# A change to a kernel

A Trainium2 kernel in raw Bass. Each change is traced through the code before it is run; then its result is given, and at the end why.

## The kernel

This version passes the check below. Parts that the changes do not touch are left out, as marked.

~~~python
import math
import numpy as np
import concourse.bass as bass
from concourse import mybir
from contextlib import ExitStack
F32 = mybir.dt.float32
ALU = mybir.AluOpType
ACT = mybir.ActivationFunctionType
X_AXIS = mybir.AxisListType.X
P = 128
BATCH, SEQ, DIM = 4, 512, 128
TOKENS = BATCH * SEQ
TILES = TOKENS // P
GROUPS = 4
GROUP = TOKENS // GROUPS
TPG = TILES // GROUPS
# ... lines 17 to 19 left out
LEAD = 2
# ... lines 21 to 32 left out
        self.tensor, self.floats, self.at = tensor, floats, 0
    def reset(self, at=0):
        self.at = at
    def take(self, *shape, parts=P):
        n = int(np.prod(shape))
        assert self.at + n <= self.floats, (self.at, n)
        view = self.tensor[0:parts, self.at:self.at + n]
        self.at += n
        if len(shape) == 2:
            view = view.rearrange("p (a b) -> p a b", a=shape[0])
        elif len(shape) == 3:
            view = view.rearrange("p (a b c) -> p a b c", a=shape[0], b=shape[1])
        elif len(shape) == 4:
            view = view.rearrange("p (a b c d) -> p a b c d", a=shape[0], b=shape[1], c=shape[2])
        return view
# ... lines 48 to 60 left out
        self.ps = ctx.enter_context(nc.psum_tensor("ps", [P, 8, 512], F32))
        self.sems, self.blocks = {}, 0
    def sem(self, name):
        if name not in self.sems:
            self.sems[name] = self.ctx.enter_context(self.nc.semaphore(name))
        return self.sems[name]
def bc(ap, n):
    return ap.unsqueeze(2).broadcast_to([ap.shape[0], ap.shape[1], n])
def hold(k, eng, name, value):
    eng.wait_ge(k.sem(name), value)
    eng.sem_inc(k.sem("holds"), 1)
def use_table(k, a, function):
    a.activation(k.spare[:, :], k.ident[:, 0:1], function)
# ... lines 74 to 102 left out
def transpose_act(k, a, n, dst, gain=None, shift=None):
    for g in range(GROUPS):
        a.wait_ge(k.sem("ln_transposed"), n * GROUPS + g + 1)
        to = dst[:, g * GROUP:(g + 1) * GROUP]
        if gain is None:
            a.activation(to, k.ps[:, g, :], ACT.Copy).then_inc(k.sem("xT_ready"), 1)
        else:
            a.activation(to, k.ps[:, g, :], ACT.Identity, bias=shift, scale=gain).then_inc(k.sem("xT_ready"), 1)
# ... lines 111 to 152 left out
def gates_out_act(k, a, n, rows, chunks, dram_count, pairs_before):
    a.wait_ge(k.sem("gates_turned"), n + 1)
    a.activation(rows, k.ps[:, 5, 0:chunks * P], ACT.Copy).then_inc(k.sem("gate_rows"), 1)
# ... lines 156 to 238 left out
def relu_moe_act(k, a, m, n, ln):
# ... lines 240 to 243 left out
    a.activation(b["logits"], b["logits"], ACT.Exp).then_inc(k.sem("gate_exp"), 1)
    gates_out_act(k, a, k.gate_stores[m], b["rows"], 1, None, None)
    base = n * E0 * STEPS0
    with a.Fori(0, E0 // 2) as i:
        for s in range(2):
            at = base + i * (2 * STEPS0) + s * STEPS0
            a.wait_ge(k.sem("moe0_hidden"), at + LEAD)
            for step in range(STEPS0):
# ... lines 252 to 255 left out
                a.activation(b["relu"][:, step % 4, :], k.ps[:, 4 + step % 4, :], ACT.Relu,
                             bias=b["w"][:, s, 2 * F0 + c:2 * F0 + c + 1]).then_inc(k.sem("moe0_relu"), 1)
    a.wait_ge(k.sem("moe0_down"), LEAD + base + E0 * STEPS0)
    add_back_act(k, a, k.back_calls[m], b["yT"], 0.5)
def relu_moe_dve(k, v, m, n, ln):
# ... lines 261 to 268 left out
    v.tensor_reduce(b["sum"], b["logits"], X_AXIS, ALU.add)
# ... lines 270 to 276 left out
    with v.Fori(0, E0 // 2) as i:
# ... lines 278 to 292 left out
HEAD_RUNS = BATCH * HEADS
KTILES = SEQ // P
SPAN = SEQ + KTILES * P - P
class Attention:
    def __init__(self, name, blocks, width, causal=False, bias=False):
        self.name, self.blocks, self.width, self.causal, self.bias = name, blocks, width, causal, bias
        self.heads = P // width
        self.hold = min(self.heads, 4)
        self.steps = self.hold * KTILES
        self.rounds = self.heads // self.hold
A0 = Attention("a0", 8, HD0)
A1 = Attention("a1", 1, HD1, bias=True)
A3 = Attention("a3", 1, HD1, causal=True)
def attention_layout(k, c):
# ... lines 307 to 310 left out
    b["mask"] = a.take(c.heads)
    b["q"], b["k"] = a.take(TOKENS), a.take(TOKENS)
    b["v"] = a.take(TILES, P)
    b["qm"] = a.take(c.hold, SEQ)
    b["p"] = a.take(2, SEQ)
    b["pT"] = a.take(2, SEQ)
    b["negmax"], b["sum"] = a.take(c.steps), a.take(c.steps)
# ... lines 318 to 320 left out
    if c.bias:
        b["s"] = a.take(2, SEQ)
        b["toeplitz"] = a.take(c.hold, SPAN)
# ... lines 324 to 331 left out
    else:
        b["attT"] = a.take(TOKENS)
# ... lines 334 to 336 left out
def attention_sync(k, sp, m, n, ln, c):
# ... lines 338 to 341 left out
    sp.dma_start(b["mask"], k.ins[c.name + "_mask"]).then_inc(ready, 16)
# ... lines 343 to 346 left out
    def load(i):
        sp.dma_start(b["w"], w[bass.ds(i, 1), :, :].rearrange("a p c -> (a p) c")).then_inc(weights, 16)
    load(0)
    if c.blocks > 1:
        with sp.Fori(0, c.blocks - 1) as i:
            sp.wait_ge(k.sem("v_projected"), (wb + 1) * GROUPS + i * GROUPS)
            load(i + 1)
    if c.bias:
# ... lines 355 to 362 left out
        shifted = bass.AP(tensor=k.rel_dram.tensor, offset=k.rel_dram.offset + P - 1,
# ... lines 364 to 366 left out
        with sp.Fori(0, BATCH) as bt:
            with sp.Fori(0, c.rounds) as r:
                for s in range(c.hold):
                    sp.wait_ge(k.sem("toeplitz_used"), bt * c.heads + r * c.hold + (s + 1))
                    src = k.toeplitz_dram[bass.ds(r * c.hold + s, 1), :, :].rearrange("h p m -> (h p) m")
                    sp.dma_start(b["toeplitz"][:, s, :], src).then_inc(k.sem(f"toeplitz{s}"), 16)
def attention_loops(eng, c, head0, block_of_heads, begin, iteration):
    if c.blocks > 1:
        with eng.Fori(0, c.blocks) as blk:
            head = head0 + blk * (BATCH * c.heads)
            block_of_heads(blk)
            begin(head, 0)
            with eng.Fori(0, BATCH - 1) as bt:
                iteration(head0 + blk * (BATCH * c.heads) + bt * c.heads, bt, 0, False)
            iteration(head + (BATCH - 1) * c.heads, BATCH - 1, 0, True)
    else:
        block_of_heads(0)
        with eng.Fori(0, BATCH) as bt:
            head = head0 + bt * c.heads
            begin(head, bt)
            with eng.Fori(0, c.rounds - 1) as r:
                iteration(head0 + bt * c.heads + r * c.hold, bt, r, False)
            iteration(head + (c.rounds - 1) * c.hold, bt, c.rounds - 1, True)
def attention_pe(k, pe, m, n, ln, c):
    b = attention_layout(k, c)
    head0, wb = k.att_calls[m] * HEAD_RUNS, k.att_blocks[m]
    pe.wait_ge(k.sem("ln_done"), ln + (2 if c.bias else 1))
    transpose_pe(k, pe, ln, k.xn)
    pe.wait_ge(k.sem("xT_ready"), (k.xt_calls[m] + 1) * GROUPS)
    if c.bias:
# ... lines 397 to 402 left out
    pe.wait_ge(k.sem(c.name + "_loaded"), 16 * (6 if c.bias else 3))
    def block_of_heads(blk):
        pe.wait_ge(k.sem("att_w"), 16 * (wb + 1) + 16 * blk)
        pe.wait_ge(k.sem("heads_done"), LEAD + head0 + blk * (BATCH * c.heads))
# ... lines 407 to 419 left out
        hold(k, pe, "v_ready", GROUPS * (wb + 1) + GROUPS * blk)
    def scores(head, bt, step):
        s, j = divmod(step % c.steps, KTILES)
        at = head * KTILES
        if j == 0:
            pe.wait_ge(k.sem("queries_masked"), head + (step // KTILES + 1))
        if c.bias:
            pe.wait_ge(k.sem("maxima"), at + (step - 1 + LEAD))
        else:
            pe.wait_ge(k.sem("probs"), at + (step - 1 + LEAD))
        cols = (j + 1) * P if c.causal else SEQ
        o = pe.matmul(k.ps[:, step % 2, 0:cols], b["qm"][:, s, j * P:(j + 1) * P],
                      b["k"][:, bass.ds(bt * SEQ, cols)], start=True, stop=not c.causal)
        if c.causal:
            o = pe.matmul(k.ps[:, step % 2, j * P:(j + 1) * P], k.ident[:, :], b["tri"],
                          start=False, stop=True)
        o.then_inc(k.sem("scores"), 1)
    def iteration(head, bt, r, last):
        at = head * KTILES
# ... lines 439 to 446 left out
        def values(step):
            s, j = divmod(step, KTILES)
            tiles = j + 1 if c.causal else KTILES
            pe.wait_ge(k.sem("probs_copied"), at + (step + 1 + LEAD))
            if j == 0:
                pe.wait_ge(k.sem("heads_done"), head + (s - 1 + LEAD))
            for t in range(tiles):
                o = pe.matmul(k.ps[:, 4 + s % 2, j * c.width:(j + 1) * c.width],
                              b["pT"][:, step % 2, t * P:(t + 1) * P],
                              b["v"].rearrange("p t d -> p (t d)")
                              [:, bass.ds(bt * SEQ + r * (c.hold * c.width) + (t * P + s * c.width), c.width)],
                              start=(t == 0), stop=(t == tiles - 1))
            o.then_inc(k.sem("values"), 1)
        for step in range(c.steps):
            turn(step)
            if step + 2 < c.steps:
                scores(head, bt, step + 2)
            elif not last:
                scores(head, bt + (1 if c.rounds == 1 else 0), step + 2)
            if step >= 1:
                values(step - 1)
        values(c.steps - 1)
    def begin(head, bt):
        scores(head, bt, 0)
        scores(head, bt, 1)
    attention_loops(pe, c, head0, block_of_heads, begin, iteration)
    pe.wait_ge(k.sem("heads_done"), LEAD + head0 + HEAD_RUNS)
    if c.blocks > 1:
        with pe.Fori(0, TILES // 2) as i:
# ... lines 476 to 503 left out
def attention_act(k, a, m, n, ln, c):
# ... lines 505 to 507 left out
    if c.bias:
# ... lines 509 to 512 left out
        a.activation(b["rel"].rearrange("h (a b) -> h a b", a=2), k.ps[0:HEADS, 6:8, :], ACT.Copy)\
# ... lines 514 to 516 left out
    def block_of_heads(blk):
        a.wait_ge(k.sem("heads_done"), LEAD + head0 + blk * (BATCH * c.heads))
        for g in range(GROUPS):
            for half, dst in enumerate((b["q"], b["k"])):
                a.wait_ge(k.sem("qk_projected"), 8 * wb + 2 * g + half + 1 + 8 * blk)
                to, src = dst[:, g * GROUP:(g + 1) * GROUP], k.ps[:, 4 * half + g, :]
                if c.bias:
                    o = a.activation(to, src, ACT.Identity, bias=b["vec"][:, 2 + half:3 + half])
                else:
                    o = a.activation(to, src, ACT.Copy)
                o.then_inc(k.sem("qk_ready"), 1)
    def iteration(head, bt, r, last):
        at = head * KTILES
        for step in range(c.steps):
            cols = (step % KTILES + 1) * P if c.causal else SEQ
            a.wait_ge(k.sem("maxima"), at + (step + 1 + LEAD))
            a.wait_ge(k.sem("probs_turned"), at + (step - 1 + LEAD))
            src = b["s"][:, step % 2, :] if c.bias else k.ps[:, step % 2, 0:cols]
            a.activation(b["p"][:, step % 2, 0:cols], src, ACT.Exp, bias=b["negmax"][:, step:step + 1],
                         scale=-1.0 if c.bias else 1.0, accum_out=b["sum"][:, step:step + 1])\
                .then_inc(k.sem("probs"), 1)
    attention_loops(a, c, head0, block_of_heads, lambda head, bt: None, iteration)
    a.wait_ge(k.sem("heads_done"), LEAD + head0 + HEAD_RUNS)
    if c.blocks > 1:
        with a.Fori(0, TILES // 2) as i:
            for s in range(2):
                a.wait_ge(k.sem("gelu_turned"), LEAD + i * 4)
                a.activation(b["gelu"][:, s, :], b["att"][:, bass.ds(i * 2 + s, 1), :].rearrange("p a c -> p (a c)"),
                             ACT.Gelu).then_inc(k.sem("att_gelu"), 1)
            for s in range(2):
                for h in range(2):
# ... lines 548 to 550 left out
                    a.activation(b["gT"][:, s, h * 512:(h + 1) * 512], k.ps[:, 2 * s + h, :], ACT.Copy)\
                        .then_inc(k.sem("gelu_copied"), 1)
    else:
        for g in range(GROUPS):
            a.wait_ge(k.sem("att_turned"), (n + k.flat_calls[m]) * GROUPS + g + 1)
            a.activation(b["attT"][:, g * GROUP:(g + 1) * GROUP], k.ps[:, g, :], ACT.Copy)\
                .then_inc(k.sem("att_copied"), 1)
def attention_dve(k, v, m, n, ln, c):
# ... lines 559 to 561 left out
    if c.bias:
        norm_dve(k, v, ln + 1, k.xn[:, :, :], k.xn[:, :, :], b["sq"])
    v.wait_ge(k.sem(c.name + "_loaded"), 16 * (6 if c.bias else 3))
    def block_of_heads(blk):
        for g in range(GROUPS):
            v.wait_ge(k.sem("v_projected"), GROUPS * wb + g + 1 + GROUPS * blk)
            to, src = b["v"][:, g * TPG:(g + 1) * TPG, :], k.ps[:, g, :].rearrange("p (a b) -> p a b", a=TPG)
            if c.bias:
# ... lines 570 to 573 left out
        hold(k, v, "qk_ready", 8 * (wb + 1) + 8 * blk)
    def mask(head, bt, r, s):
        if s >= c.hold:
            v.wait_ge(k.sem("scores"), head * KTILES + ((s - c.hold + 1) * KTILES + LEAD))
        v.tensor_scalar(b["qm"][:, s % c.hold, :], b["q"][:, bass.ds(bt * SEQ, SEQ)],
                        b["mask"][:, bass.ds(r * c.hold + s % c.hold, 1)], None, ALU.mult)\
            .then_inc(k.sem("queries_masked"), 1)
    def maximum(head, step):
        at = head * KTILES
        s, j = divmod(step % c.steps, KTILES)
        cols = (j + 1) * P if c.causal else SEQ
        negmax = b["negmax"][:, step % c.steps:step % c.steps + 1]
        if c.bias:
            if j == 0:
                v.wait_ge(k.sem(f"toeplitz{s}"), head * (16 // c.hold) + (16 - head0 * (16 // c.hold)
                                                                     + (16 if step >= c.steps else 0)))
            v.wait_ge(k.sem("probs"), at + (step - 1 + LEAD))
            hold(k, v, "scores", at + (step + 1 + LEAD))
            v.tensor_tensor_reduce(b["s"][:, step % 2, :], k.ps[:, step % 2, :],
                                   b["toeplitz"][:, s, 384 - j * P:384 - j * P + SEQ], -1.0, 3.0e38,
                                   ALU.add, ALU.min, negmax).then_inc(k.sem("maxima"), 1)
# ... lines 595 to 597 left out
        else:
            v.wait_ge(k.sem("scores"), at + (step + 1 + LEAD))
            v.tensor_reduce(negmax, k.ps[:, step % 2, 0:cols], X_AXIS, ALU.max, negate=True)\
                .then_inc(k.sem("maxima"), 1)
    blocks_loop = {}
    def iteration(head, bt, r, last):
        at = head * KTILES
        def copy(step):
            cols = (step % KTILES + 1) * P if c.causal else SEQ
            v.wait_ge(k.sem("values"), at + (step - 1 + LEAD))
            v.wait_ge(k.sem("probs_turned"), at + (step + 1 + LEAD))
            v.tensor_copy(b["pT"][:, step % 2, 0:cols], k.ps[:, 2 + step % 2, 0:cols])\
                .then_inc(k.sem("probs_copied"), 1)
        def finish(s):
            total = b["sum"][:, KTILES * s:KTILES * s + KTILES]
            v.wait_ge(k.sem("values"), at + (KTILES * (s + 1) + LEAD))
            v.reciprocal(total, total)
            v.drain()
            col = r * (c.hold * c.width) + s * c.width
            if c.blocks > 1:
                col = blocks_loop["blk"] * P + col
            out = b["att"][:, bass.ds(bt * KTILES, KTILES), bass.ds(col, c.width)]
            v.tensor_tensor(out, k.ps[:, 4 + s % 2, 0:KTILES * c.width].rearrange("p (a b) -> p a b", a=KTILES),
                            bc(total, c.width), ALU.mult).then_inc(k.sem("heads_done"), 1)
        for step in range(c.steps):
            copy(step)
            s, j = divmod(step, KTILES)
            if not last and j == KTILES - 3 and s:
                mask(head, bt + 1 if c.rounds == 1 else bt, r if c.rounds == 1 else r + 1, c.hold + s - 1)
            if step + 2 < c.steps or not last:
                maximum(head, step + 2)
            if j == 1 and s:
                finish(s - 1)
        if not last:
            mask(head, bt + 1 if c.rounds == 1 else bt, r if c.rounds == 1 else r + 1, 2 * c.hold - 1)
        finish(c.hold - 1)
    def begin(head, bt):
        for s in range(c.hold):
            mask(head, bt, 0, s)
        maximum(head, 0)
        maximum(head, 1)
# ... lines 639 to 641 left out
    if c.bias:
        v.sem_inc(k.sem("toeplitz_used"), c.hold)
    attention_loops(v, c, head0, first_block, begin, iteration)
    if c.blocks > 1:
        v.tensor_tensor(k.x[:, :, :], k.x[:, :, :], k.xn[:, :, :], ALU.add)
        with v.Fori(0, TILES // 2) as i:
            for s in range(2):
                xt = k.x[:, bass.ds(i * 2 + s, 1), :].rearrange("p a d -> p (a d)")
# ... lines 650 to 654 left out
    else:
        if c.bias:
# ... lines 657 to 663 left out
def lay_out_attention(a, i):
    import numpy as _np
    c, f = _np.ascontiguousarray, _np.float32
    feature = _np.arange(P)
    for at, n in ((A0, "a0"), (A1, "a1"), (A3, "a3")):
        a[n + "_mask"] = c((feature[:, None] // at.width == _np.arange(at.heads)[None, :]).astype(f)
                           * f(1.0 / math.sqrt(at.width)))
# ... lines 671 to 682 left out
    pos = _np.arange(-(SEQ - 1), SEQ, dtype=f)[:, None]
    div = _np.exp(_np.arange(0, HD1, 2, dtype=f) * f(-math.log(10000.0) / HD1)).astype(f)
# ... lines 685 to 692 left out
def swiglu_layout(k):
# ... lines 694 to 703 left out
    b["hT"] = a.take(TOKENS)
# ... lines 705 to 719 left out
def swiglu_sync(k, sp, m, n, ln):
# ... lines 721 to 726 left out
    def load(s, e):
        sp.dma_start(b["w"][:, s, :], k.ins["l2_w"][bass.ds(e, 1), :, :].rearrange("a p c -> (a p) c"))\
            .then_inc(k.sem(f"moe2_w{s}"), 16)
        sp.dma_start(b["enorm"][:, s, :], k.ins["l2_enorm"][bass.ds(e, 1), :].rearrange("a c -> (a c)")
# ... lines 731 to 733 left out
    with sp.Fori(0, E2 // 2 - 1) as i:
# ... lines 735 to 737 left out
def swiglu_pairs(eng, body):
    body(0, 0, True)
    body(1, 1, False)
    with eng.Fori(1, E2 // 2) as i:
# ... lines 742 to 803 left out
def swiglu_act(k, a, m, n, ln):
# ... lines 805 to 812 left out
    a.activation(b["g"], b["l"], ACT.Exp).then_inc(k.sem("pair_exp"), 1)
# ... lines 814 to 832 left out
def swiglu_dve(k, v, m, n, ln):
# ... lines 834 to 848 left out
    for r, mask in enumerate(("mask1", "mask2")):
        v.tensor_tensor(b["pick"], b["logits"], b[mask], ALU.mult)
# ... lines 851 to 870 left out
    def output_norm(ee, e, s):
# ... lines 872 to 878 left out
        v.tensor_tensor(b["factor"], b["factor"], b["gates"][:, bass.ds(e - 1, 1), :].rearrange("p a t -> p (a t)"),
# ... lines 880 to 925 left out
def small_layout(k):
# ... lines 927 to 929 left out
    b["yT"] = a.take(TOKENS)
# ... lines 931 to 934 left out
    for name in ("logits", "cur", "mask", "chosen", "probs"):
        b[name] = a.take(TILES, E3)
    b["gates"] = a.take(E3, TILES)
    b["best"], b["top"], b["sum"] = a.take(TILES), a.take(TILES), a.take(TILES)
# ... lines 939 to 941 left out
    b["gb"] = a.take(2, TOKENS)
# ... lines 943 to 946 left out
def small_sync(k, sp, m, n, ln):
# ... lines 948 to 955 left out
    def load(s, pair):
        got = k.sem(f"moe3_w{s}")
        sp.dma_start(b["w"][:, s, :], k.ins["l3_w"][bass.ds(pair + 1, 1), :, :].rearrange("a p c -> (a p) c"))\
            .then_inc(got, 16)
        for h in range(2):
            row = k.gates_dram[bass.ds(pair * (2 * TILES) + h * TILES, TILES), :].rearrange("t p -> (t p)")
# ... lines 962 to 964 left out
    with sp.Fori(0, E3 // 4 - 1) as i:
# ... lines 966 to 968 left out
def small_units(eng, body):
    body(0, 1)
    with eng.Fori(0, E3 // 4) as i:
# ... lines 972 to 989 left out
        at = (n * UNITS + unit) * GROUPS
# ... lines 991 to 1013 left out
def small_act(k, a, m, n, ln):
# ... lines 1015 to 1018 left out
    a.activation(b["probs"], b["probs"], ACT.Exp).then_inc(k.sem("moe3_exp"), 1)
    gates_out_act(k, a, k.gate_stores[m], b["rows"], 4, None, None)
    def body(unit, units, i=None):
        at = (n * UNITS + unit) * GROUPS
# ... lines 1023 to 1032 left out
def small_dve(k, v, m, n, ln):
# ... lines 1034 to 1042 left out
    for r in range(TOP3):
        first_of_largest(k, v, b["cur"], b["best"], b["mask"], b["rank"], b["top"])
# ... lines 1045 to 1047 left out
        v.tensor_tensor(b["chosen"], b["chosen"], b["mask"], ALU.add)
        if r < TOP3 - 1:
            v.scalar_tensor_tensor(b["cur"], b["mask"], NEG, b["cur"], ALU.mult, ALU.add)
# ... lines 1051 to 1053 left out
    v.tensor_reduce(b["sum"], b["probs"], X_AXIS, ALU.add)
    v.drain()
    v.reciprocal(b["sum"], b["sum"])
    v.drain()
    v.tensor_tensor(b["probs"], b["probs"], bc(b["sum"], E3), ALU.mult)
# ... lines 1059 to 1061 left out
    v.tensor_reduce(b["sum"], b["probs"], X_AXIS, ALU.add)
    v.drain()
    v.reciprocal(b["sum"], b["sum"])
    v.drain()
    v.tensor_tensor(b["probs"], b["probs"], bc(b["sum"], E3), ALU.mult)
    v.wait_ge(k.sem("places_ready"), n + 1)
    v.tensor_scalar(b["mask"], k.ps[:, 5, :].rearrange("p (t e) -> p t e", t=TILES), float(CAPACITY), None, ALU.is_lt)
    v.drain()
    v.tensor_tensor(b["gates"].rearrange("p e t -> p t e"), b["probs"], b["mask"], ALU.mult)\
        .then_inc(k.sem("gates_ready"), 1)
    def body(unit, units, i=None):
        at = (n * UNITS + unit) * GROUPS
# ... lines 1074 to 1092 left out
def lay_out_small(a, i):
    import numpy as _np
    c, f = _np.ascontiguousarray, _np.float32
    feature = _np.arange(P)
# ... lines 1097 to 1109 left out
TWO_PI = 2.0 * math.pi
# ... lines 1111 to 1114 left out
LN2_2 = math.log(2.0) - LN2_1
ROUNDER = 12582912.0
EXP_TERMS = 8
def s4d_layout(k):
# ... lines 1119 to 1145 left out
    b["bias"] = a.take(P)
# ... lines 1147 to 1151 left out
    b["yT"] = a.take(TOKENS)
# ... lines 1153 to 1155 left out
def s4d_sync(k, sp, m, n, ln):
# ... lines 1157 to 1166 left out
    sp.dma_start(b["bias"], k.ins["s4_bias"].partition_broadcast(P)).then_inc(k.sem("s4_weights"), 16)
# ... lines 1168 to 1173 left out
def s4d_pe(k, pe, m, n, ln):
    b = s4d_layout(k)
    iters = P // CHUNK4
    with pe.Fori(0, iters) as i:
        pe.wait_ge(k.sem("s4_staged"), i + 1)
        hold(k, pe, "s4_kernel", LEAD + i)
# ... lines 1180 to 1185 left out
    for half in range(2):
# ... lines 1187 to 1197 left out
        for half in range(2):
# ... lines 1199 to 1215 left out
def s4d_act(k, a, m, n, ln):
    b = s4d_layout(k)
    a.wait_ge(k.sem("s4_exponents"), 1)
    a.activation(b["mag1"], b["zr"], ACT.Exp).then_inc(k.sem("s4_magnitudes"), 1)
    a.activation(b["magr"], b["magr"], ACT.Exp).then_inc(k.sem("s4_magnitudes"), 1)
    a.activation(b["magq"], b["magq"], ACT.Exp).then_inc(k.sem("s4_magnitudes"), 1)
# ... lines 1222 to 1226 left out
    a.activation(b["kf"].rearrange("p (h f) d -> p h (f d)", h=2), k.ps[:, 4:6, :], ACT.Copy)\
        .then_inc(k.sem("s4_kernel_copied"), 1)
    yg = b["yg"].rearrange("p (b t) d -> p b t d", t=4)
    for t in range(4):
        a.wait_ge(k.sem("s4_convolved"), t + 1)
        a.activation(yg[:, :, t, :], k.ps[:, 4 + t, :].rearrange("p (b d) -> p b d", b=BATCH), ACT.Gelu)\
            .then_inc(k.sem("s4_gelu"), 1)
    transpose_act(k, a, k.xt_calls[m], b["yT"])
def s4d_dve(k, v, m, n, ln):
# ... lines 1236 to 1245 left out
    ts(j, y, 1.0 / math.log(2.0), ROUNDER, T.mult, T.add)
# ... lines 1247 to 1251 left out
    ts(b["ex"], r, 1.0 / math.factorial(EXP_TERMS), 1.0 / math.factorial(EXP_TERMS - 1), T.mult, T.add)
    for term in range(EXP_TERMS - 2, -1, -1):
        tt(b["ex"], b["ex"], r, T.mult)
        ts(b["ex"], b["ex"], 1.0 / math.factorial(term), None, T.add, ALU.bypass)
# ... lines 1256 to 1280 left out
    angle(b["unit"][:, 0, :], b["zi"], scratch[:, 0:P], 0.25, math.pi / 2)
# ... lines 1282 to 1314 left out
    with v.Fori(0, P // CHUNK4) as i:
        v.tensor_copy(b["sr"][:, 0, :], fr[:, bass.ts(i, CHUNK4 * RSTEP)])
        v.tensor_copy(b["sq_"][:, 0, :], fq[:, bass.ts(i, CHUNK4 * QSTEPS)])
# ... lines 1318 to 1320 left out
        v.tensor_copy(b["k32"][:, :, bass.ts(i, CHUNK4)].rearrange("r q d -> r d q"),
# ... lines 1322 to 1326 left out
    p1, p2 = (b[p].rearrange("p (b d) -> p b d", b=BATCH) for p in ("p1", "p2"))
    for f in range(4):
        v.wait_ge(k.sem("s4_spectrum"), f + 1)
        xr, xi = (k.ps[:, 2 * (f % 2) + h, :].rearrange("p (b d) -> p b d", b=BATCH) for h in range(2))
        kr, ki = (kf[:, 4 * h + f, :].unsqueeze(1).broadcast_to([P, BATCH, P]) for h in range(2))
        yr, yi = (b["y"][:, 4 * h + f, :].rearrange("p (b d) -> p b d", b=BATCH) for h in range(2))
# ... lines 1333 to 1343 left out
    v.tensor_tensor(k.x[:, :, :], k.x[:, :, :], b["bias"].unsqueeze(1).broadcast_to([P, TILES, P]), T.add)
# ... lines 1345 to 1350 left out
def lay_out_s4d(a, i):
# ... lines 1352 to 1356 left out
    a["s4_steps"] = _np.concatenate([_np.arange(RSTEP), RSTEP * _np.arange(QSTEPS)]).astype(f)
    turns = _np.repeat(_np.array([[0.25, 0.25, 0.5], [0.0, 0.5, 0.75]]), N2, axis=0)
    a["s4_shifts"] = c(_np.concatenate([turns, turns * TWO_PI], axis=1).astype(f))
    steps, freq = _np.arange(SEQ), _np.arange(SEQ)
    angle = ((2 * freq[None, :] + 1) * steps[:, None] % (4 * SEQ)) * (TWO_PI / (4 * SEQ))
    both = _np.concatenate([_np.cos(angle), -_np.sin(angle)], axis=1)
    a["dft_forward"] = c(both.reshape(4, P, 2 * SEQ).transpose(1, 0, 2).astype(f))
    a["dft_back"] = c((both.T / SEQ).reshape(8, P, SEQ).transpose(1, 0, 2).astype(f))
    a["s4_w"], a["s4_bias"] = c(i["L2_attn_W"].T), i["L2_attn_b"]
HEADSL, HDL, WINDOW = 8, 64, 64
INNER = HEADSL * HDL
PAIRS = HEADSL // 2
LAYERS = 2
# ... lines 1370 to 1376 stand in the diff
    a.reset()
    b = {}
    b["y"] = a.take(TILES, P)
    b["wqkv"] = a.take(3, INNER)
    b["wo"] = a.take(PAIRS, P)
    b["w1"] = a.take(2, CH, P)
    b["w2"] = a.take(CH, P)
# ... lines 1384 to 1390 stand in the diff
    b["qT"] = a.take(PAIRS, TOKENS)
    b["kT"] = a.take(PAIRS, P + TOKENS)
    b["v"] = a.take(1 + TILES, INNER)
    temp = a.at
    b["hs"] = a.take(TPG, P)
    b["qk"] = a.take(TPG, 2 * INNER)
    b["qsq"] = a.take(2, 2 * INNER)
    b["norms"] = a.take(2, 2 * HEADSL)
    b["swp"] = a.take(2 * INNER)
# ... lines 1400 to 1406 stand in the diff
    b["sum"] = a.take(2, HEADSL)
    b["o"] = a.take(2, INNER)
    b["oT"] = a.take(2, INNER)
    a.reset(temp)
    b["sq"] = a.take(TILES, P)
    b["ge"] = a.take(2, GROUP)
    b["hid"] = a.take(2, CH, GROUP)
    return b
def local_sync(k, sp, m, n, ln):
# ... lines 1416 to 1418 left out
    sp.dma_start(b["mask"], k.ins["lf_mask"]).then_inc(once, 16)
# ... lines 1420 to 1423 left out
    for layer in range(LAYERS):
        ll = n * LAYERS + layer
        w, w_ffn = k.sem("lf_weights"), k.sem("lf_ffn_weights")
        if layer:
            sp.wait_ge(k.sem("lf_layer_done"), ll)
        sp.dma_start(b["wqkv"], k.ins["lf_wqkv"][layer, :, :]).then_inc(w, 16)
        sp.dma_start(b["scales"], k.ins["lf_scales"][layer, :].partition_broadcast(P)).then_inc(w, 16)
        sp.dma_start(b["wo"], k.ins["lf_wo"][layer, :, :]).then_inc(w_ffn, 16)
# ... lines 1432 to 1435 left out
        for part in range(2):
            sp.wait_ge(k.sem("lf_y_ready"), 2 * ll + part + 1)
            moved = k.sem("lf_shifted")
            sp.dma_start(k.xn[1:P, :, high], b["y"][0:P - 1, :, high]).then_inc(moved, 16)
            for bt in range(BATCH):
                t = bt * TPG
                sp.dma_start(k.xn[0:1, t + 1:t + TPG, high], b["y"][P - 1:P, t:t + TPG - 1, high]).then_inc(moved, 16)
def sequences(eng, sequence):
    with eng.Fori(0, BATCH - 1) as bt:
        sequence(bt, False)
    sequence(BATCH - 1, True)
SHIFTS = 16 * (1 + BATCH)
def local_pe(k, pe, m, n, ln):
    b = local_layout(k)
    for layer in range(LAYERS):
        ll = n * LAYERS + layer
        pe.wait_ge(k.sem("lf_halves_joined"), 2 * ll + 1)
        pe.wait_ge(k.sem("lf_shifted"), SHIFTS * (2 * ll + 1))
        transpose_pe(k, pe, 0, k.xn)
        pe.wait_ge(k.sem("xT_ready"), (k.xt_calls[m] + 2 * layer + 1) * GROUPS)
        pe.wait_ge(k.sem("lf_weights"), 32 * (ll + 1))
# ... lines 1457 to 1463 left out
        def sequence(bt, last):
            tile = ll * TILES + bt * TPG
            for t in range(TPG):
                if t + 3 < TPG or not last:
                    project(tile, t + 3)
                pe.wait_ge(k.sem("lf_rotated"), tile + (t + 1 + LEAD))
                pe.wait_ge(k.sem("lf_keys"), tile + (t + LEAD))
                for c in range(2 * PAIRS):
                    o = pe.transpose(k.ps[:, 6 + c // PAIRS, c % PAIRS * P:(c % PAIRS + 1) * P],
                                     b["qr"][:, t % 2, c * P:(c + 1) * P], k.ident[:, :])
                o.then_inc(k.sem("lf_turned"), 1)
        for t in range(3):
            project(ll * TILES, t)
# ... lines 1477 to 1499 stand in the diff
                pe.wait_ge(k.sem("lf_probs_copied_dve"), at + (u + LEAD))
                for c in range(8):
                    o = pe.transpose(k.ps[:, 4 + c // 4, c % 4 * P:(c % 4 + 1) * P],
                                     b["p"][:, u % 2, c // 2, c % 2 * P:(c % 2 + 1) * P], k.ident[:, :])
                o.then_inc(k.sem("lf_probs_turned"), 1)
            def values(u):
                t = u // 2
# ... lines 1507 to 1520 stand in the diff
                pe.wait_ge(k.sem("lf_out"), tile + (t + 1 + LEAD))
                pe.wait_ge(k.sem("lf_out_copied"), tile + (t + LEAD))
                for c in range(PAIRS):
                    o = pe.transpose(k.ps[:, 7, c * P:(c + 1) * P], b["o"][:, t % 2, c * P:(c + 1) * P], k.ident[:, :])
# ... lines 1525 to 1546 stand in the diff
        with pe.Fori(0, GROUPS // 2) as i:
            at = ll * GROUPS * CH + i * (2 * CH)
            group = ll * GROUPS + i * 2
            def up(step):
                g, c = divmod(step, CH)
                if step >= 2:
                    pe.wait_ge(k.sem("lf_hidden"), at + (step - 1 + LEAD))
                for half in range(2):
                    o = pe.matmul(k.ps[:, 2 * (step % 2) + half, :], b["w1"][:, half, c, :],
                                  k.xT[:, bass.ds(i * (2 * GROUP) + g * GROUP, GROUP)], start=True, stop=True)
# ... lines 1557 to 1570 left out
def local_act(k, a, m, n, ln):
    b = local_layout(k)
    norm_act(k, a, ln, k.xn[:, :, :], b["sq"])
    for layer in range(LAYERS):
        ll = n * LAYERS + layer
# ... lines 1576 to 1578 left out
        use_table(k, a, ACT.Sqrt)
        def keep(bt, tile, t):
# ... lines 1581 to 1586 left out
            a.activation(b["qk"][:, t % TPG, :].rearrange("p (a b) -> p a b", a=2), qk, ACT.Copy)
            a.activation(b["v"].rearrange("p t d -> p (t d)")[:, bass.ds(bt * (TPG * INNER) + (t + 1) * INNER, INNER)],
                         k.ps[:, 3 * (t % 2) + 2, :], ACT.Copy).then_inc(k.sem("lf_squared"), 1)
# ... lines 1590 to 1592 left out
        def sequence(bt, last):
            tile = ll * TILES + bt * TPG
            for t in range(TPG):
                if t + 2 < TPG or not last:
                    keep(bt, tile, t + 2)
                if t + 1 < TPG or not last:
                    lengths(tile, t + 1)
                a.wait_ge(k.sem("lf_turned"), tile + (t + 1 + LEAD))
                for half, (dst, first) in enumerate((("qT", 0), ("kT", P))):
                    o = a.activation(b[dst][:, :, bass.ds(bt * SEQ + (t * P + first), P)],
                                     k.ps[:, 6 + half, :].rearrange("p (a b) -> p a b", a=PAIRS), ACT.Copy)
                o.then_inc(k.sem("lf_keys"), 1)
        keep(0, ll * TILES, 0)
        keep(0, ll * TILES, 1)
# ... lines 1607 to 1640 stand in the diff
        with a.Fori(0, GROUPS // 2) as i:
            at = ll * GROUPS * CH + i * (2 * CH)
            a.wait_ge(k.sem("lf_hidden"), at + LEAD)
            for step in range(2 * CH):
                c = step % CH
                a.wait_ge(k.sem("lf_up"), at + (step + 1))
                if step >= 2:
                    a.wait_ge(k.sem("lf_hidden"), at + (step - 1 + LEAD))
                a.activation(b["ge"][:, step % 2, :], k.ps[:, 2 * (step % 2) + 1, :], ACT.Gelu,
                             bias=b["vec"][:, 2 + CH + c:3 + CH + c]).then_inc(k.sem("lf_gelu"), 1)
def local_dve(k, v, m, n, ln):
# ... lines 1652 to 1658 left out
    v.memset(b["kT"][:, :, 0:P], 0.0)
# ... lines 1660 to 1663 left out
    for layer in range(LAYERS):
        ll = n * LAYERS + layer
        v.tensor_copy(k.xn[:, :, low], b["y"][:, :, low]).then_inc(k.sem("lf_halves_joined"), 1)
        v.wait_ge(k.sem("lf_weights"), 32 * (ll + 1))
        sc = b["scales"].unsqueeze(1)
        v.tensor_tensor(b["tc"], b["cos"], sc.broadcast_to([P, TPG, 2, HDL]), ALU.mult)
        for half in range(2):
# ... lines 1671 to 1675 left out
        def stage(bt, tile, t):
            v.wait_ge(k.sem("lf_projected"), tile + (t - 3 + LEAD if t > 1 else LEAD))
            v.tensor_copy(b["hs"][:, t % TPG, :], k.xT[:, bass.ds(bt * SEQ + t * P, P)]).then_inc(k.sem("lf_staged"), 1)
        def add_squares(tile, t):
            v.wait_ge(k.sem("lf_squared"), tile + (t + 1 + LEAD))
            v.tensor_reduce(b["norms"][:, t % 2, :], b["qsq"][:, t % 2, :].rearrange("p (h d) -> p h d", d=HDL), X_AXIS,
                            ALU.add).then_inc(k.sem("lf_summed"), 1)
        def rotate(tile, t):
# ... lines 1684 to 1689 left out
            qk = b["qk"][:, t, :].rearrange("p (h d) -> p h d", d=HDL)
            v.tensor_tensor(qk, qk, bc(norms, HDL), ALU.mult)
            v.drain()
            qk, turned, swapped = (x.rearrange("p (a h d) -> p a h d", a=2, d=HDL)
# ... lines 1694 to 1699 left out
            v.tensor_tensor(turned, qk, b["tc"][:, t, :, :].unsqueeze(2).broadcast_to([P, 2, HEADSL, HDL]), ALU.mult)
# ... lines 1701 to 1703 left out
        def sequence(bt, last):
            tile = ll * TILES + bt * TPG
            for t in range(TPG):
                if t + 1 < TPG or not last:
                    add_squares(tile, t + 1)
                if not last:
                    stage(bt, tile, t + TPG)
                rotate(tile, t)
        for t in range(TPG):
            stage(0, ll * TILES, t)
# ... lines 1714 to 1742 stand in the diff
                v.wait_ge(k.sem("lf_values"), at + (2 * t + 2 + LEAD))
                total = b["sum"][:, t % 2, :]
                v.reciprocal(total, total)
                v.drain()
                v.tensor_tensor(b["o"][:, t % 2, :].rearrange("p (h d) -> p h d", d=HDL),
                                k.ps[:, 6, :].rearrange("p (h d) -> p h d", d=HDL), bc(total, HDL), ALU.mult)\
                    .then_inc(k.sem("lf_out"), 1)
# ... lines 1750 to 1773 stand in the diff
        v.wait_ge(k.sem("lf_ffn_weights"), 80 * (ll + 1))
        v.wait_ge(k.sem("lf_shifted"), SHIFTS * (2 * ll + 2))
        norm_dve(k, v, ln + 1 + layer, k.xn[:, :, :], k.xn[:, :, :], b["sq"])
        v.tensor_tensor(b["y"], b["y"], b["b2"].unsqueeze(1).broadcast_to([P, TILES, P]), ALU.add)
        v.drain()
        with v.Fori(0, GROUPS // 2) as i:
            at = ll * GROUPS * CH + i * (2 * CH)
            group = ll * GROUPS + i * 2
            v.wait_ge(k.sem("lf_down"), group + LEAD)
            def add(g):
                v.wait_ge(k.sem("lf_down"), group + (g + 1 + LEAD))
                yg = b["y"][:, bass.ds(i * (2 * TPG) + g * TPG, TPG), :]
                v.tensor_tensor(yg, k.ps[:, 4 + g, :].rearrange("p (a b) -> p a b", a=TPG), yg, ALU.add)\
                    .then_inc(k.sem("lf_ffn_added"), 1)
# ... lines 1788 to 1806 left out
def lay_out_local(a, i):
# ... lines 1808 to 1811 left out
    a["lf_wo"] = c(i["L1_ffn_wo"].reshape(LAYERS, PAIRS, P, DIM).transpose(0, 2, 1, 3).reshape(LAYERS, P, PAIRS * DIM))
    w1 = _np.zeros((LAYERS, DIM, 2, CH * P), f)
    w1[:, :, :, :HID] = i["L1_ffn_w1"].reshape(LAYERS, DIM, 2, HID)
    a["lf_w1"] = w1.reshape(LAYERS, DIM, 2 * CH * P)
    w2 = _np.zeros((LAYERS, CH * P, DIM), f)
    w2[:, :HID] = i["L1_ffn_w2"]
    a["lf_w2"] = c(w2.reshape(LAYERS, CH, P, DIM).transpose(0, 2, 1, 3).reshape(LAYERS, P, CH * DIM))
    b1 = _np.zeros((LAYERS, 2, CH * P), f)
    b1[:, :, :HID] = i["L1_ffn_b1"].reshape(LAYERS, 2, HID)
# ... lines 1821 to 1827 stand in the diff
    inv = (f(1.0) / f(10000.0) ** (half / f(HDL))).astype(f)
    t = _np.arange(SEQ, dtype=f)
    freqs = (t[:, None] * inv[None, :]).astype(_np.float64)
    base = ((half + 0.4 * HDL) / (1.4 * HDL)).astype(_np.float64)
    scale = base[None, :] ** ((t - SEQ // 2) / float(WINDOW // 2))[:, None]
    cos, sin = _np.cos(freqs), _np.sin(freqs)
    def table(x, lower):
        both = _np.stack([_np.concatenate([lower * x * z, x * z], axis=1) for z in (scale, 1.0 / scale)], axis=1)
        return c(both.reshape(TPG, P, 2, HDL).transpose(1, 0, 2, 3).astype(f))
# ... lines 1837 to 1911 left out
def lay_out(i):
# ... lines 1913 to 1915 left out
    a = {"x": i["L0_attn_X"], "ident": _np.eye(P, dtype=f), "rank": _np.arange(32, 0, -1).astype(f)}
# ... lines 1917 to 1925 left out
def kernel(**inputs):
# ... lines 1927 to 1935 left out
    out = nc.dram_tensor("out_x", (BATCH, SEQ, DIM), _mybir.dt.float32, kind="ExternalOutput").ap()
    build(nc, ins, out)
    return _run(nc, [arrays], core_ids=[0]).results[0]["out_x"]
~~~

## The check

Each version is built for the chip and then run in the instruction-level simulator with its race detector on. The run must end, and the outputs must be finite and agree with the reference within bounds. A version can fail by a data race, a semaphore race, a deadlock, NaN or inf, wrong values, a read of memory that it has not written, or a refusal by the build. The simulator fills memory that was never written with NaN and refuses most reads of bytes that still belong to an earlier tile. The race detector takes semaphore waits and drains, with what follows from them, as order. Queue order serves between TensorE's matmuls and transposes, except in the row-tile case below; on another engine it does not order a compute instruction's write after an earlier compute instruction's read, whatever the distance. It also counts as data races, when nothing orders them, two engines on one PSUM bank and 32-partition quadrant, reads included; two matmuls from different row tiles of one tiling mode into one bank and quadrant; and two Pool instructions in which different Q7 cores both read or both write the same 16 partitions, the cores being counted from each operand's start partition. A wait on an engine's compute instruction covers its earlier compute instructions. Most reads of SBUF or PSUM bytes last written under another tensor's name are refused, padding included.

## Change 1, to the kernel above

~~~diff
--- before.py
+++ after.py
@@ -1370,7 +1370,7 @@
 QK_SCALE = 8.0
 HID = int(DIM * 4 * 2 / 3)
 CH = -(-HID // P)
-KEYS = 2 * P
+KEYS, SEEN = 2 * P, WINDOW + P
 HALVES = 2 * TPG
 def local_layout(k):
     a = k.arena
@@ -1384,7 +1384,7 @@
     b["vec"] = a.take(2 + 2 * CH)
     b["scales"] = a.take(2, HDL)
     b["b2"] = a.take(P)
-    b["mask"] = a.take(2, KEYS)
+    b["mask"] = a.take(2, SEEN)
     b["half"] = a.take(2)
     b["cos"], b["sin"] = a.take(TPG, 2, HDL), a.take(TPG, 2, HDL)
     b["tc"], b["ts"] = a.take(TPG, 2, HDL), a.take(TPG, 2, HDL)
@@ -1400,7 +1400,7 @@
     b["qr"] = a.take(2, 2 * INNER)
     a.reset(temp)
     b["qm"] = a.take(2, HEADSL, P)
-    b["s"] = a.take(2, 4, KEYS)
+    b["s"] = a.take(2, 4, SEEN)
     b["p"] = a.take(2, 4, KEYS)
     b["pT"] = a.take(2, 4, KEYS)
     b["negmax"] = a.take(2, 4)
@@ -1477,23 +1477,22 @@
         sequences(pe, sequence)
         pe.wait_ge(k.sem("lf_keys"), LEAD + (ll + 1) * TILES)
         pe.wait_ge(k.sem("lf_ffn_weights"), 80 * (ll + 1))
-        with pe.Fori(0, BATCH) as bt:
-            at = ll * BATCH * HALVES + bt * HALVES
-            tile = ll * TILES + bt * TPG
-            def scores(u):
-                t = u // 2
-                if u % 2 == 0:
-                    pe.wait_ge(k.sem("lf_queries_masked"), tile + (t + 1))
-                if u >= 2:
-                    pe.wait_ge(k.sem("lf_maxima"), at + (u - 1))
-                for h in range(4):
-                    head = 4 * (u % 2) + h
-                    o = pe.matmul(k.ps[:, 2 * (u % 2) + h // 2, h % 2 * KEYS:(h % 2 + 1) * KEYS],
-                                  b["qm"][:, t % 2, head, :],
-                                  b["kT"].rearrange("p a c -> p (a c)")
-                                  [:, bass.ds(bt * SEQ + head // 2 * (P + TOKENS) + t * P, KEYS)],
-                                  start=True, stop=True)
-                o.then_inc(k.sem("lf_scores"), 1)
+        def scores(bt, u):
+            at, tile, t = ll * BATCH * HALVES + bt * HALVES, ll * TILES + bt * TPG, u // 2
+            if u % 2 == 0:
+                pe.wait_ge(k.sem("lf_queries_masked"), tile + (t + 1))
+            if u >= 2:
+                pe.wait_ge(k.sem("lf_maxima"), at + (u - 1))
+            for h in range(4):
+                head = 4 * (u % 2) + h
+                o = pe.matmul(k.ps[:, 2 * (u % 2) + h // 2, h % 2 * SEEN:(h % 2 + 1) * SEEN],
+                              b["qm"][:, t % 2, head, :],
+                              b["kT"].rearrange("p a c -> p (a c)")
+                              [:, bass.ds(bt * SEQ + (head // 2 * (P + TOKENS) + t * P + KEYS - SEEN), SEEN)],
+                              start=True, stop=True)
+            o.then_inc(k.sem("lf_scores"), 1)
+        def sequence(bt, last):
+            at, tile = ll * BATCH * HALVES + bt * HALVES, ll * TILES + bt * TPG
             def turn(u):
                 pe.wait_ge(k.sem("lf_probs"), at + (u + 1 + LEAD))
                 pe.wait_ge(k.sem("lf_probs_copied_act"), at + (u + LEAD))
@@ -1507,14 +1506,14 @@
                 pe.wait_ge(k.sem("lf_probs_copied_act"), at + (u + 1 + LEAD))
                 pe.wait_ge(k.sem("lf_probs_copied_dve"), at + (u + 1 + LEAD))
                 if u % 2 == 0:
-                    pe.wait_ge(k.sem("lf_added"), tile + (t + LEAD))
+                    pe.wait_ge(k.sem("lf_out"), tile + (t + LEAD))
                 for h in range(4):
                     head = 4 * (u % 2) + h
                     for c in range(2):
                         o = pe.matmul(k.ps[:, 6, head * HDL:(head + 1) * HDL],
                                       b["pT"][:, u % 2, h, c * P:(c + 1) * P],
                                       b["v"].rearrange("p t d -> p (t d)")
-                                      [:, bass.ds(bt * (TPG * INNER) + (t + c) * INNER + head * HDL, HDL)],
+                                      [:, bass.ds(bt * (TPG * INNER) + ((t + c) * INNER + head * HDL), HDL)],
                                       start=(c == 0), stop=(c == 1))
                 o.then_inc(k.sem("lf_values"), 1)
             def turn_out(t):
@@ -1525,22 +1524,25 @@
                 o.then_inc(k.sem("lf_out_turned"), 1)
             def project_out(t):
                 pe.wait_ge(k.sem("lf_out_copied"), tile + (t + 1 + LEAD))
+                pe.wait_ge(k.sem("lf_added"), tile + (t - 1 + LEAD))
                 for c in range(PAIRS):
-                    o = pe.matmul(k.ps[:, 6, 0:P], b["oT"][:, t % 2, c * P:(c + 1) * P], b["wo"][:, c, :],
-                                  start=(c == 0), stop=(c == PAIRS - 1))
+                    o = pe.matmul(k.ps[:, 2 * (t % 2), 2 * SEEN:2 * SEEN + P], b["oT"][:, t % 2, c * P:(c + 1) * P],
+                                  b["wo"][:, c, :], start=(c == 0), stop=(c == PAIRS - 1))
                 o.then_inc(k.sem("lf_out_projected"), 1)
-            scores(0)
-            scores(1)
             for u in range(HALVES):
                 turn(u)
-                if u + 2 < HALVES:
-                    scores(u + 2)
+                if u + 2 < HALVES or not last:
+                    scores(bt, u + 2)
+                if u % 2 == 0 and u:
+                    turn_out(u // 2 - 1)
+                values(u)
                 if u % 2 == 0 and u:
                     project_out(u // 2 - 1)
-                values(u)
-                if u % 2:
-                    turn_out(u // 2)
+            turn_out(TPG - 1)
             project_out(TPG - 1)
+        scores(0, 0)
+        scores(0, 1)
+        sequences(pe, sequence)
         pe.wait_ge(k.sem("ln_done"), ln + 2 + layer)
         transpose_pe(k, pe, 0, k.xn)
         pe.wait_ge(k.sem("xT_ready"), (k.xt_calls[m] + 2 * layer + 2) * GROUPS)
@@ -1607,34 +1609,37 @@
         lengths(ll * TILES, 0)
         sequences(a, sequence)
         a.wait_ge(k.sem("lf_rotated"), LEAD + (ll + 1) * TILES)
-        with a.Fori(0, BATCH) as bt:
-            at = ll * BATCH * HALVES + bt * HALVES
-            tile = ll * TILES + bt * TPG
+        use_table(k, a, ACT.Exp)
+        def exps(bt, u):
+            at, tile, t = ll * BATCH * HALVES + bt * HALVES, ll * TILES + bt * TPG, u // 2
+            a.wait_ge(k.sem("lf_maxima"), at + (u + 1))
+            if u % 2 == 0:
+                a.wait_ge(k.sem("lf_out"), tile + (t - 1 + LEAD))
+            if u > 1:
+                a.wait_ge(k.sem("lf_probs_turned"), at + (u - 1))
+            for h in range(4):
+                o = a.activation(b["p"][:, u % 2, h, KEYS - SEEN:], b["s"][:, u % 2, h, :], ACT.Exp, scale=-1.0,
+                                 bias=b["negmax"][:, u % 2, h:h + 1],
+                                 accum_out=b["sum"][:, t % 2, 4 * (u % 2) + h:4 * (u % 2) + h + 1])
+            o.then_inc(k.sem("lf_probs"), 1)
+        def sequence(bt, last):
+            at, tile = ll * BATCH * HALVES + bt * HALVES, ll * TILES + bt * TPG
             def out_copy(t):
                 a.wait_ge(k.sem("lf_out_turned"), tile + (t + 1))
-                if t >= 2:
-                    a.wait_ge(k.sem("lf_out_projected"), tile + (t - 1 + LEAD))
+                a.wait_ge(k.sem("lf_out_projected"), tile + (t - 1 + LEAD))
                 a.activation(b["oT"][:, t % 2, :], k.ps[:, 7, :], ACT.Copy).then_inc(k.sem("lf_out_copied"), 1)
-            a.wait_ge(k.sem("lf_values"), at + LEAD)
-            a.wait_ge(k.sem("lf_out_projected"), tile + LEAD)
-            a.wait_ge(k.sem("lf_out"), tile + LEAD)
             for u in range(HALVES):
-                a.wait_ge(k.sem("lf_maxima"), at + (u + 1))
-                if u >= 4 and u % 2 == 0:
-                    a.wait_ge(k.sem("lf_out"), tile + (u // 2 - 1 + LEAD))
-                for h in range(4):
-                    o = a.activation(b["p"][:, u % 2, h, :], b["s"][:, u % 2, h, :], ACT.Exp, scale=-1.0,
-                                     bias=b["negmax"][:, u % 2, h:h + 1],
-                                     accum_out=b["sum"][:, u // 2 % 2, 4 * (u % 2) + h:4 * (u % 2) + h + 1])
-                o.then_inc(k.sem("lf_probs"), 1)
+                if u + 1 < HALVES or not last:
+                    exps(bt, u + 1)
+                a.wait_ge(k.sem("lf_probs_turned"), at + (u + 1))
+                a.wait_ge(k.sem("lf_values"), at + (u - 1 + LEAD))
+                a.activation(b["pT"][:, u % 2, 0:2, :], k.ps[:, 4, :].rearrange("p (a b) -> p a b", a=2), ACT.Copy)\
+                    .then_inc(k.sem("lf_probs_copied_act"), 1)
                 if u % 2 == 0 and u:
                     out_copy(u // 2 - 1)
-                a.wait_ge(k.sem("lf_probs_turned"), at + (u + 1))
-                if u >= 2:
-                    a.wait_ge(k.sem("lf_values"), at + (u - 1 + LEAD))
-                a.activation(b["pT"][:, u % 2, 0:2, :], k.ps[:, 4, :].rearrange("p (a b) -> p a b", a=2), ACT.Copy)\
-                    .then_inc(k.sem("lf_probs_copied_act"), 1)
             out_copy(TPG - 1)
+        exps(0, 0)
+        sequences(a, sequence)
         a.wait_ge(k.sem("lf_added"), LEAD + (ll + 1) * TILES)
         norm_act(k, a, ln + 1 + layer, k.xn[:, :, :], b["sq"])
         transpose_act(k, a, k.xt_calls[m] + 2 * layer + 1, k.xT, b["vec"][:, 0:1], b["vec"][:, 1:2])
@@ -1714,29 +1719,28 @@
         add_squares(ll * TILES, 0)
         sequences(v, sequence)
         v.wait_ge(k.sem("lf_keys"), LEAD + (ll + 1) * TILES)
-        with v.Fori(0, BATCH) as bt:
+        v.memset(b["p"][:, :, :, 0:KEYS - SEEN], 0.0)
+        def queries(bt, t):
+            for half in range(2):
+                o = v.tensor_scalar(b["qm"][:, t % 2, :, :].rearrange("p (a h) c -> p a h c", h=2)[:, :, half, :],
+                                    b["qT"][:, :, bass.ds(bt * SEQ + t * P, P)], b["half"][:, half:half + 1],
+                                    QK_SCALE * math.sqrt(HDL), ALU.mult, ALU.mult)
+            o.then_inc(k.sem("lf_queries_masked"), 1)
+        def maxima(bt, u):
             at = ll * BATCH * HALVES + bt * HALVES
-            tile = ll * TILES + bt * TPG
-            def queries(t):
-                for half in range(2):
-                    o = v.tensor_scalar(b["qm"][:, t % 2, :, :].rearrange("p (a h) c -> p a h c", h=2)[:, :, half, :],
-                                        b["qT"][:, :, bass.ds(bt * SEQ + t * P, P)], b["half"][:, half:half + 1], QK_SCALE * math.sqrt(HDL),
-                                        ALU.mult, ALU.mult)
-                o.then_inc(k.sem("lf_queries_masked"), 1)
-            def maxima(u):
-                if u >= 2:
-                    v.wait_ge(k.sem("lf_probs"), at + (u - 1 + LEAD))
-                hold(k, v, "lf_scores", at + (u + 1 + LEAD))
-                for h in range(4):
-                    o = v.tensor_tensor_reduce(b["s"][:, u % 2, h, :],
-                                               k.ps[:, 2 * (u % 2) + h // 2, h % 2 * KEYS:(h % 2 + 1) * KEYS],
-                                               b["mask"][:, min(u // 2, 1), :], -1.0, 3.0e38, ALU.add, ALU.min,
-                                               b["negmax"][:, u % 2, h:h + 1])
-                o.then_inc(k.sem("lf_maxima"), 1)
+            v.wait_ge(k.sem("lf_probs"), at + (u - 1 + LEAD))
+            hold(k, v, "lf_scores", at + (u + 1 + LEAD))
+            for h in range(4):
+                o = v.tensor_tensor_reduce(b["s"][:, u % 2, h, :],
+                                           k.ps[:, 2 * (u % 2) + h // 2, h % 2 * SEEN:(h % 2 + 1) * SEEN],
+                                           b["mask"][:, min(u % HALVES // 2, 1), :], -1.0, 3.0e38, ALU.add, ALU.min,
+                                           b["negmax"][:, u % 2, h:h + 1])
+            o.then_inc(k.sem("lf_maxima"), 1)
+        def sequence(bt, last):
+            at, tile = ll * BATCH * HALVES + bt * HALVES, ll * TILES + bt * TPG
             def copy(u):
+                v.wait_ge(k.sem("lf_values"), at + (u - 1 + LEAD))
                 v.wait_ge(k.sem("lf_probs_turned"), at + (u + 1))
-                if u >= 2:
-                    v.wait_ge(k.sem("lf_values"), at + (u - 1 + LEAD))
                 v.tensor_copy(b["pT"][:, u % 2, 2:4, :], k.ps[:, 5, :].rearrange("p (a b) -> p a b", a=2))\
                     .then_inc(k.sem("lf_probs_copied_dve"), 1)
             def out(t):
@@ -1750,24 +1754,25 @@
             def add(t):
                 v.wait_ge(k.sem("lf_out_projected"), tile + (t + 1 + LEAD))
                 yt = b["y"][:, bass.ds(bt * TPG + t, 1), :].rearrange("p a d -> p (a d)")
-                v.tensor_tensor(yt, k.ps[:, 6, 0:P], yt, ALU.add).then_inc(k.sem("lf_added"), 1)
-            v.wait_ge(k.sem("lf_scores"), at + LEAD)
-            v.wait_ge(k.sem("lf_probs"), at + LEAD)
-            queries(0)
-            queries(1)
-            maxima(0)
-            maxima(1)
+                v.tensor_tensor(yt, k.ps[:, 2 * (t % 2), 2 * SEEN:2 * SEEN + P], yt, ALU.add)\
+                    .then_inc(k.sem("lf_added"), 1)
             for u in range(HALVES):
+                t = u // 2
                 copy(u)
-                if u + 2 < HALVES:
-                    maxima(u + 2)
-                if u % 2 == 0 and u:
-                    add(u // 2 - 1)
+                if u + 2 < HALVES or not last:
+                    maxima(bt, u + 2)
                 if u % 2:
-                    out(u // 2)
-                    if u // 2 + 2 < TPG:
-                        queries(u // 2 + 2)
+                    if t:
+                        add(t - 1)
+                    out(t)
+                    if t + 2 < TPG or not last:
+                        queries(bt, t + 2)
             add(TPG - 1)
+        queries(0, 0)
+        queries(0, 1)
+        maxima(0, 0)
+        maxima(0, 1)
+        sequences(v, sequence)
         v.wait_ge(k.sem("lf_added"), LEAD + (ll + 1) * TILES)
         v.sem_inc(k.sem("lf_y_ready"), 1)
         v.tensor_copy(k.xn[:, :, low], b["y"][:, :, low]).then_inc(k.sem("lf_halves_joined"), 1)
@@ -1821,7 +1826,7 @@
     a["lf_vec"] = c(_np.concatenate([i["L1_ffn_ln_g"][:, :, None], i["L1_ffn_ln_b"][:, :, None],
                                      b1.reshape(LAYERS, 2 * CH, P).transpose(0, 2, 1)], axis=2))
     a["lf_b2"] = i["L1_ffn_b2"]
-    q, key = _np.arange(P)[:, None], _np.arange(KEYS)[None, :] - P
+    q, key = _np.arange(P)[:, None], _np.arange(SEEN)[None, :] - WINDOW
     seen = (key <= q) & (key >= q - WINDOW)
     a["lf_mask"] = c(_np.stack([_np.where(seen & (key >= 0), 0, -1e30), _np.where(seen, 0, -1e30)], axis=1).astype(f))
     half = _np.arange(0, HDL, 2, dtype=f)
~~~

### Trace

1. The diff, hunk by hunk:
   - Constants: `SEEN = WINDOW + P` = 192, and `KEYS` stays 256. `b["mask"]` and `b["s"]` shrink from 256 to 192 columns.
   - PE: `scores` takes `bt` and writes `h % 2 * SEEN` slices in banks 0-3. `sequence` runs through `sequences`, with scores two steps ahead across sequences.
   - PE: `values` waits on `lf_out` instead of `lf_added`. `project_out` moves from bank 6 to bank `2 * (t % 2)`, columns 384:512, with a new `lf_added` wait. `turn_out` moves one step later.
   - ACT: `use_table(Exp)` is added. `exps` runs one step ahead and writes columns 64:256 of `b["p"]`. The waits of `out_copy` and of the `pT` copy become unconditional.
   - DVE: a memset of `b["p"]` columns 0:64. `queries` and `maxima` run across sequences. `add` reads the new place and moves to odd steps.
   - Host: the mask covers keys from -64.

2. Layout and mask. Could the narrower key window be misaligned? The key slice starts at `t * P + KEYS - SEEN` = t·128+64. `kT` has 128 leading pad columns, so the first key is t·128-64, and the host has `_np.arange(SEEN) - WINDOW`, which agrees. Probability columns 64:256 then match value blocks t and t+1 with c = 0 and 1, and columns 0:64 are zero by the memset. For u = 8, `min(u % HALVES // 2, 1)` = 0, the first-tile mask. The indices are consistent.

3. Is the zeroed part of `b["p"]` written before PE reads it? The DVE memset precedes `maxima(0, 0)`. `exps` waits on `lf_maxima`, and PE `turn` waits on `lf_probs`. A wait covers earlier DVE instructions, so the chain closes. `exps` starts at column 64 and never touches the zeros.

4. Bank shape. Two 192-column scores fill 0:384 of a bank, and the projection takes 2·192 to 512. The whole fits 512 fp32, with no matmul crossing a bank. The column ranges are disjoint, but the Trainium skill's PSUM page states that two engines on one bank and quadrant collide even at disjoint columns, reads included. Ordering must therefore be by bank.

5. Deadlock over the new lookahead?
   - DVE u=1 does `copy(1)`, `maxima(3)`, `out(0)`, `queries(2)`.
   - `exps(4)` in ACT step 3 waits on `out(0)`, which is already issued by then.
   - `project_out(1)` in PE step 4 waits for `add(0)`, from DVE step 3. `add(0)` waits for `project_out(0)`, from PE step 2, which needs `out_copy(0)` from ACT step 2, and that needs `turn_out(0)`, earlier in PE step 2.
   - At the sequence end, `scores(bt, 8)` in PE step 6 needs query tile 4, masked in DVE step 5.
   - The last trip passes `last` True and issues no lookahead.
   No cycle appears.

6. Bank 6. With the projection gone, `values` for the next tile needs only that DVE `out` has read the bank. `lf_out` at `tile + (t + LEAD)` gives exactly that. For t=1 it covers `out(0)`. The replaced wait is sound. Bank 7 is guarded by `lf_out_copied` as before.

7. Bank 0 at PE step u=2, where `project_out(0)` writes bank `2 * (0 % 2)` = 0. Which DVE reads of bank 0 are near? DVE step 2 issues `copy(2)` and then `maxima(bt, 4)`, whose heads 0 and 1 read bank `2 * (4 % 2) + h // 2` = 0, columns 0:384. Does PE await that read? The PE order is `turn(2)`, `scores(4)`, `turn_out(0)`, `values(2)`, `project_out(0)`, with these waits among others:
   - `scores(4)` waits `lf_maxima` at+3, so maxima 0 to 2.
   - `turn_out(0)` waits `lf_out` for `out(0)`, a DVE instruction of step 1.
   - `values(2)` waits `lf_probs_copied_dve` for `copy(2)`, which is issued before `maxima(4)`, so it does not cover it.
   - `project_out(0)` waits `lf_out_copied` for `out_copy(0)`, and `lf_added` at `tile - 1 + LEAD`, an earlier tile's add.

8. Could ACT carry the missing order through `out_copy(0)`? ACT step 2 first runs `exps(bt, 3)`, which waits `lf_maxima` at+4, so maxima 0 to 3. It then waits for `probs_turned` of step 2 and a `values` count, and copies `pT`. `out_copy(0)` waits `lf_out_turned` and `lf_out_projected`. The wait for `maxima(4)`, at+5, sits in `exps(4)` at ACT step 3, after `out_copy(0)`. In the other direction, `maxima(4)` waits `lf_probs` (exps 0 to 2) and `lf_scores` at+5+LEAD, with nothing about `lf_out_projected`. So DVE reading bank 0 and PE writing bank 0 stand with no order either way.

9. Does the same recur?
   - For t=1 at u=4 the projection writes bank 2. The last DVE read there is `maxima(5)` of step 3, before `copy(4)`, which `values(4)` awaits. That case closes.
   - For t=2 at u=6 it writes bank 0 beside `maxima(8)`. In a non-last sequence this repeats the open pair.

10. The read side: DVE `add(0)` in step 3 reads bank 0, after `copy(3)`, `maxima(5)`. PE step 4 runs `scores(6)` into bank 0. Its own wait is maxima 0 to 4, and `turn(4)` asks for `exps(4)` and `copy(3)`, both obtainable before `add(0)`. The `lf_added` wait for `add(0)` comes later, in `project_out(1)`. This is a second unordered pair on bank 0.

11. Weighing. Layout, mask, zero fill, bank 6 reuse and progress hold. The first fault met is in the first sequence: `project_out(0)` against `maxima(4)` in bank 0 over all partitions, with `scores(6)` against `add(0)` following. No printed semaphore orders either pair, and the check counts two engines on one bank as a data race. The forecast is a data race report on PSUM bank 0.

Verdict before the run: it fails with a data race (chance of passing: 6 in 100).

### Result

The version failed with a data race.

~~~text
PsumBankConflict: PSUM bank conflict (core 0): PE WRITE(ps) and the earlier DVE READ(ps) both use PSUM bank 0, partitions 0-31, and nothing orders them: the earlier instruction is DVE instruction #1266 and engine PE is only synchronized with DVE instructions through #1263.
Prior Instruction I-1643 : DVE TENSOR_TENSOR_REDUCE_ADD_MIN out=[dt.float32@arena_set+35786:[[45600, 128], [1, 192]], dt.float32@arena_set+41227:[[45600, 128], [1, 1]]] in=[dt.float32@ps_set+192:[[4096, 128], [1, 192]], dt.float32@arena_set+5704:[[45600, 128], [1, 192]], 300000000000000000000000000000000000000, -1] isa_opcode=174 verify=True op_name=TENSOR_TENSOR_REDUCE_ADD_MIN rd1_en=True subdim=0 shape=CustomDveShape.TTSS imm2=0.0 row=1 perf_max=0 stateful=False 
Current Instruction I-7866 :  PE Matmult wait:S[lf_added]>=R[PE_tmp_7863] out=[dt.float32@ps_set+384:[[4096, 128], [1, 128]]] in=[dt.float32@arena_set+3584:[[45600, 128], [1, 128]], dt.float32@arena_set+42274:[[45600, 128], [1, 128]]] start_tensor_calc=True stop_tensor_calc=False tile_size=(128, 128) tile_position=(0, 0) 
~~~

## Trying a fix

Steps 7, 8 and 10 found this. The DVE read at `ps_set+192` is a head of `maxima(4)`, instruction #1266; the PE matmul writes `ps_set+384` in `project_out(0)`, with DVE known only through #1263. Odd `t` also leaves `scores(7)` unordered against `add(1)`. Bank 2 throughout, earlier `add` and exact `lf_added` waits close all pairs.

~~~diff
--- before.py
+++ after.py
@@ -1484,4 +1484,6 @@
             if u >= 2:
                 pe.wait_ge(k.sem("lf_maxima"), at + (u - 1))
+            if u >= 2 and u % 2:
+                pe.wait_ge(k.sem("lf_added"), tile + ((u - 3) // 2 + LEAD))
             for h in range(4):
                 head = 4 * (u % 2) + h
@@ -1525,7 +1527,7 @@
             def project_out(t):
                 pe.wait_ge(k.sem("lf_out_copied"), tile + (t + 1 + LEAD))
-                pe.wait_ge(k.sem("lf_added"), tile + (t - 1 + LEAD))
+                pe.wait_ge(k.sem("lf_added"), tile + (t + LEAD))
                 for c in range(PAIRS):
-                    o = pe.matmul(k.ps[:, 2 * (t % 2), 2 * SEEN:2 * SEEN + P], b["oT"][:, t % 2, c * P:(c + 1) * P],
+                    o = pe.matmul(k.ps[:, 2, 2 * SEEN:2 * SEEN + P], b["oT"][:, t % 2, c * P:(c + 1) * P],
                                   b["wo"][:, c, :], start=(c == 0), stop=(c == PAIRS - 1))
                 o.then_inc(k.sem("lf_out_projected"), 1)
@@ -1755,5 +1757,5 @@
                 v.wait_ge(k.sem("lf_out_projected"), tile + (t + 1 + LEAD))
                 yt = b["y"][:, bass.ds(bt * TPG + t, 1), :].rearrange("p a d -> p (a d)")
-                v.tensor_tensor(yt, k.ps[:, 2 * (t % 2), 2 * SEEN:2 * SEEN + P], yt, ALU.add)\
+                v.tensor_tensor(yt, k.ps[:, 2, 2 * SEEN:2 * SEEN + P], yt, ALU.add)\
                     .then_inc(k.sem("lf_added"), 1)
             for u in range(HALVES):
@@ -1762,7 +1764,7 @@
                 if u + 2 < HALVES or not last:
                     maxima(bt, u + 2)
+                if u % 2 == 0 and u:
+                    add(t - 1)
                 if u % 2:
-                    if t:
-                        add(t - 1)
                     out(t)
                     if t + 2 < TPG or not last:
~~~

`values(2t+2)` awaits `copy(2t+2)`, which follows `maxima(2t+3)`, so bank 2 is free for `project_out(t)`. `add(t)` now precedes `maxima(2t+5)`, so the new wait in `scores(2t+5)` can be met. `scores(3)` awaits the preceding sequence's last add, and `project_out(3)` is ordered after `maxima(9)` by `lf_out`. The remaining risks are the start count of `lf_added`, likely LEAD, and a fault hidden so far; both look small. Chance of passing: 86 in 100.

The patched version passed the check.

The pass confirms that bank 2 removes the reported conflict; the patched version was not run on a chip. It cures the fault but adds a wait more than needed: for t = 0 to 2 the `lf_added` wait of `project_out(t)` is already met through `values(2t+2)`, whose `copy(2t+2)` follows `add(t-1)`.

False is "Odd `t` also leaves `scores(7)` unordered against `add(1)`": `maxima(7)` awaits `scores(7)` before `add(1)`. "Steps 7, 8 and 10 found this" holds for steps 7 and 8 only, since step 10 names another pair. Moving `add` creates the need for the new wait: with `add` in the odd steps, `maxima(2t+5)` awaits `scores(2t+5)` before `add(t)`. The forecast's start count guesses at left-out lines.

## Why change 1 failed

The deciding rule is in the check: two engines on one PSUM bank and 32-partition quadrant race when nothing orders them, reads included, even at disjoint columns. In the passing kernel before the change the projection used bank 6, apart from the scores' banks 0 to 3.

A chip would be harmed if the accesses overlap: the Trainium skill's PSUM page reports errors and wrong data for a TensorE write beside a VectorE read, disjoint columns included.

The trace in hindsight. Step 7 decided it, and step 8 closed the route through ACT.

Step 5 is false in "`project_out(1)` in PE step 4 waits for `add(0)`": its wait is `tile + (1 - 1 + LEAD)`, met by adds of earlier tiles.

Step 10 is false for the same count in "The `lf_added` wait for `add(0)` comes later, in `project_out(1)`": that wait is in `project_out(2)`.

Step 10 is also false in "This is a second unordered pair on bank 0", and step 11 in "No printed semaphore orders either pair". Besides `lf_maxima`, `scores(6)` waits `lf_queries_masked` at `tile + (3 + 1)`, for `queries(bt, 3)`, which DVE issues after `add(0)` in step 3. That wait covers `add(0)`, so of the two pairs only that of `project_out` and `maxima` is open. None of this alters the outcome.

The order of the lookahead in step 5 is not settled by the failing run, nor by the patched version, which moves `add` to even steps.

To carry over. When a PSUM result moves into spare columns of a bank that another engine reads in a lookahead loop, list each access by another engine to that bank in the same quadrants, and check that waits, with what follows from them, order it before or after the write, since disjoint columns do not separate engines.
